# Graph neural network layers over sorted edges, ending in attention layers

A Trainium2 kernel in raw Bass, and a series of changes to it. Each change is traced through the code, then its result is given.

The kernel sorts edge records by counting: VectorE and TensorE compute positions in the `SORTS` loops, ScalarE stages records in `rec_ring`, and Pool scatters them to DRAM with indirect DMAs. Each aggregation pass in `PASSES` then works through groups of `GT` tiles in two ring halves: Pool stages indices in `idx_ring` and gathers table rows into `row_ring`, VectorE builds weighted one-hots in `dw_ring`, and TensorE accumulates their products in PSUM. Between passes VectorE runs the norms, gates and dense epilogues, ScalarE supplies square roots, exponentials and copies, and the sync engine stores each new node table to DRAM. Explicit semaphores with cumulative counts order all of this, for example `tiles_done`, `idx_staged`, `table_written` and `var_ready`/`std_ready`, with targets built from pass and layer counts, from the loop index and bases such as `pass_base`, or from Pool's `group` register.

## The inputs

The reference program's inputs, by name, type and shape:

~~~text
x: float32 [3125, 128]
src: int32 [100000]
dst: int32 [100000]
edge_attr_16: float32 [100000, 16]
edge_type_1000: int32 [100000]
edge_weight: float32 [100000]
L0_gnn_W: float32 [128, 128]
L0_gnn_b: float32 [128]
L1_gnn_W_self: float32 [2, 128, 128]
L1_gnn_W_neigh: float32 [2, 128, 128]
L1_gnn_bias: float32 [2, 128]
L2_gnn_r: float32 [1000, 128]
L2_gnn_gamma: float32 [128]
L2_gnn_beta: float32 [128]
L2_gnn_kernels: float32 [1, 128]
L3_gnn_Ws: float32 [5, 128, 128]
L3_gnn_Wes: float32 [5, 16, 128]
L3_gnn_a_srcs: float32 [5, 128]
L3_gnn_a_dsts: float32 [5, 128]
L3_gnn_a_edges: float32 [5, 128]
L3_gnn_biases: float32 [5, 128]
L3_gnn_mid_ws: float32 [3, 128, 128]
~~~

## The kernel

This version passes the check below. Parts that the changes do not touch are left out, as marked.

~~~python
from contextlib import ExitStack
import math
import numpy as np
import concourse.bass as bass
from concourse import mybir
F32, I32, U32, BF16 = mybir.dt.float32, mybir.dt.int32, mybir.dt.uint32, mybir.dt.bfloat16
ALU = mybir.AluOpType
ACT = mybir.ActivationFunctionType
AX_X = mybir.AxisListType.X
P = 128
D = 128
BIG = 1e38
RW = 12
F_SRC, F_DST, F_TYPE, F_W, F_VALID, F_C = 0, 1, 2, 3, 4, 5
GT = 8
ST = 4
SCAN_C = 7
ALPHA, THETA, ATT_SLOPE, OUT_SLOPE, EPS = 0.2, 0.2, 0.2, 0.01, 1e-5
def ceil_to(x, m):
    return -(-x // m) * m
def build(nc, a, out):
    x_in, W0 = a["x"], a["L0_gnn_W"]
    N = x_in.shape[0]
    E = a["src"].shape[0]
    ED = a["edge_attr_16"].shape[1]
    R = a["L2_gnn_r"].shape[0]
    NL = a["L3_gnn_Ws"].shape[0]
    MID = a["L3_gnn_mid_ws"].shape[0]
    NB = -(-N // P)
    TAIL = N - (NB - 1) * P
    EP = 125
    EC = E // EP
    assert EP * EC == E and EC % (2 * ST) == 0 and EC % GT == 0 and R % EP == 0
    EA_COLS = 100
    EA_CHUNKS = EC // EA_COLS
    ITEMS = E + N
    NT_LOW = ceil_to(EC + NB, 2 * ST)
    NT_HIGH = ceil_to(-(-ITEMS // P), 2 * ST)
    NT_D = ceil_to((ITEMS + NB * (P - 1)) // P, 2 * GT)
    NT_S = ceil_to((E + NB * (P - 1)) // P, 2 * GT)
    NT_A = P * SCAN_C
    assert NT_D + GT <= NT_A and NT_S <= NT_D and NT_HIGH <= NT_D and NT_LOW <= NT_D
    DUMP = NT_D * P
    SPARE = 2 * DUMP
    ROWS = SPARE + 2 * ST
    BLANKS = 8
    BLANK_T = NT_D // BLANKS
    assert BLANK_T * BLANKS == NT_D
    SQ = SCAN_C * P
    BATCHES = [(b, min(4, NB - b)) for b in range(0, NB, 4)]
    NBT = len(BATCHES)
    def scratch(name, shape, dt):
        return nc.dram_tensor(name, shape, dt, kind="Internal").ap()
# ... lines 54 to 61 left out
    SORTS = [(EC, NB, rec_src), (NT_LOW, P, rec_low), (NT_HIGH, NB, rec_dst)]
# ... lines 63 to 65 left out
    PASSES = [("dst", "valid", True, True), ("dst", "w", True, True), ("dst", "w", True, True),
              ("dst", "valid", True, False), ("dst_rel", "valid", False, False),
              ("src", "valid", False, False), ("src_rel", "neg", False, True)]
    PASSES += [("dst", "alpha", True, True)] * NL
    pass_base = [0]
    for kind, _, _, _ in PASSES:
        pass_base.append(pass_base[-1] + (NT_D if kind[:3] == "dst" else NT_S) // GT)
    DENSE = [1, 2, 2] + [1] * (NL + MID)
    dense_t, dense_b = [0], [0]
# ... lines 75 to 77 left out
    def m_rows(l):
        return 3 if l == 0 else 2 + 2 * l
    def m_mid(l):
        return 3 + 2 * l
    SG = NT_D // GT
    with ExitStack() as ctx:
        def sb(name, shape, dt=F32):
            return ctx.enter_context(nc.sbuf_tensor(name, shape, dt))
        def sem(name):
            return ctx.enter_context(nc.semaphore(name))
        ps = ctx.enter_context(nc.psum_tensor("ps", [P, 8, 512], F32))
        psf = ps[:].rearrange("p b c -> p (b c)")
        acc = psf[:, 0:NB * D]
        X = sb("X", [P, NB, D])
        H = sb("H", [P, NB, D])
        AGG = sb("AGG", [P, NB, D])
        TA = sb("TA", [P, NB, D])
        TB = sb("TB", [P, NB, D])
        REC = sb("REC", [P, NT_D, RW])
# ... lines 97 to 108 left out
        node_id = sb("node_id", [P, NB])
        is_node = sb("is_node", [P, NB])
        guard = sb("guard", [1, 1])
        w0 = sb("w0", [P, D])
# ... lines 113 to 115 left out
        w_mid = sb("w_mid", [P, MID, D])
        b0 = sb("b0", [P, D])
        b1 = sb("b1", [P, 2, D])
        gamma = sb("gamma", [P, D])
# ... lines 120 to 125 left out
        firsts = sb("firsts", [P, 3, 3])
        deg_dst = sb("deg_dst", [P, NB])
        deg_src = sb("deg_src", [P, NB])
        rdeg = sb("rdeg", [P, NB])
        rs_dst = sb("rs_dst", [P, NB])
        rs_src = sb("rs_src", [P, NB])
        cnt = sb("cnt", [P, NB])
        col1 = sb("col1", [P, 1])
        base_col = sb("base_col", [P, P])
        base = sb("base", [P, 3, P])
        tiles_of = sb("tiles_of", [P, NB])
        tiles_i = sb("tiles_i", [P, NB], I32)
        tiles_end = sb("tiles_end", [P, 2, NB])
        blk_d = sb("blk_d", [1, NT_A], I32)
        blk_s = sb("blk_s", [1, NT_A], I32)
        smallA = sb("smallA", [P, NB])
        smallB = sb("smallB", [P, NB])
        smallC = sb("smallC", [P, NB])
        bn_tmp = sb("bn_tmp", [P, D])
        vcol = sb("vcol", [P, 1])
        vproj = sb("vproj", [P, NL * ED])
        posf = sb("posf", [P, 2, ST])
        inv = sb("inv", [P, 2, ST])
        pos_ring = sb("pos_ring", [P, 2, ST], U32)
        rec_ring = sb("rec_ring", [P, 2, ST, RW])
        oh_ring = sb("oh_ring", [P, 2, ST, P], BF16)
        oh_shi_t = sb("oh_shi_t", [P, GT, NB], BF16)
        bn_row = sb("bn_row", [P, D])
        t_src = sb("t_src", [P, NT_D], U32)
        t_type = sb("t_type", [P, NT_D], U32)
        t_lo = sb("t_lo", [P, NT_A])
        t_w = sb("t_w", [P, NT_D])
        t_valid = sb("t_valid", [P, NT_D])
        t_c = sb("t_c", [P, NL, NT_D])
        t_srchi = sb("t_srchi", [P, NT_D])
        t_alpha = sb("t_alpha", [P, NT_A])
        idx_ring = sb("idx_ring", [P, 2, GT], U32)
        row_ring = sb("row_ring", [P, 2, GT, D])
        dw_ring = sb("dw_ring", [P, 2, GT, P])
# ... lines 165 to 173 left out
        def scan_view(i):
            return recf[:, i * SQ:(i + 1) * SQ]
# ... lines 176 to 215 left out
        hsg = TB[:, 4, 0:GT]
        idx_of = {"dst": t_src, "dst_rel": t_type, "src": s_dst, "src_rel": s_type}
        wt_of = {("dst", "valid"): t_valid, ("dst", "w"): t_w, ("dst", "alpha"): t_alpha,
                 ("src", "valid"): s_valid, ("src", "neg"): s_neg}
        def tiles_bank(t):
            return psf[:, t * 1024:(t + 1) * 1024].rearrange("p (j c) -> p j c", c=P)
# ... lines 222 to 227 left out
        blank_ready = sem("blank_ready")
        blanked = sem("blanked")
        attr_loaded = [sem(f"attr_loaded{i}") for i in range(2)]
        attr_used = sem("attr_used")
# ... lines 232 to 236 left out
        counts_summed = sem("counts_summed")
        sort_ready = sem("sort_ready")
        onehot_ready = sem("onehot_ready")
        prefix_ready = sem("prefix_ready")
        prefix_read = sem("prefix_read")
        pos_ready = sem("pos_ready")
        rec_staged = sem("rec_staged")
        scattered = [sem(f"scattered{i}") for i in range(2)]
        rec_loaded = sem("rec_loaded")
# ... lines 246 to 252 left out
        neigh_loaded = sem("neigh_loaded")
        var_ready = sem("var_ready")
        std_ready = sem("std_ready")
        table_rows = sem("table_rows")
        table_written = sem("table_written")
        rel_loaded = sem("rel_loaded")
        rel_rows = sem("rel_rows")
        idx_staged = sem("idx_staged")
        landed = [[sem(f"landed{s}_{i}") for i in range(2)] for s in range(2)]
        LANDED_SPLIT = 6
# ... lines 263 to 285 left out
        NCONST = 2
        block = ctx.enter_context(nc.Block())
        @block.sync
        def _(sp):
# ... lines 290 to 327 left out
            def store_table(k, rows):
                sp.wait_ge(table_rows, k + 1)
                sp.dma_start(table.rearrange("(b p) f -> p b f", p=P), rows[:, :, :]).then_inc(table_written, 16)
            store_table(0, AGG)
            store_table(1, H)
# ... lines 333 to 335 left out
            sp.wait_ge(rel_rows, 1)
            sp.dma_start(table_r.rearrange("(p t) d -> p t d", p=EP), relr).then_inc(table_written, 16)
            store_table(3, H)
            for l in range(NL):
                store_table(4 + l, TA)
                first = l * (SG + 1)
                def lo_group(g, h, ready):
                    sp.wait_ge(oht_ready, ready)
                    for s, dram in enumerate((srclo_d, dstlo_d)):
                        sp.dma_start(lo_ring[:, h, s, :],
                                     dram[bass.ds(g * GT * P, GT * P)].partition_broadcast(P)).then_inc(lo_landed[h], 16)
                sp.wait_ge(parts_ready, l + 1)
                with sp.Fori(0, SG // 2) as i:
                    for h in range(2):
                        lo_group(i * 2 + h, h, i * 2 + (first + h + 1))
# ... lines 351 to 356 left out
        def _(act):
            loads = [(w0[:], W0), (w_self[:], a["L1_gnn_W_self"].rearrange("l k d -> k l d")),
                     (w_neigh[:], a["L1_gnn_W_neigh"].rearrange("l k d -> k l d")),
                     (w_gat[:], a["L3_gnn_Ws"].rearrange("l k d -> k l d")),
                     (w_mid[:], a["L3_gnn_mid_ws"].rearrange("l k d -> k l d")),
                     (b0[:], a["L0_gnn_b"].partition_broadcast(P)),
                     (gamma[:], a["L2_gnn_gamma"].partition_broadcast(P)),
                     (beta[:], a["L2_gnn_beta"].partition_broadcast(P)),
                     (kern[:], a["L2_gnn_kernels"].rearrange("o d -> (o d)").partition_broadcast(P)),
                     (b1[:].rearrange("p l d -> p (l d)"), a["L1_gnn_bias"].rearrange("l d -> (l d)").partition_broadcast(P)),
                     (a_src[:].rearrange("p l d -> p (l d)"), a["L3_gnn_a_srcs"].rearrange("l d -> (l d)").partition_broadcast(P)),
                     (a_dst[:].rearrange("p l d -> p (l d)"), a["L3_gnn_a_dsts"].rearrange("l d -> (l d)").partition_broadcast(P)),
                     (b3[:].rearrange("p l d -> p (l d)"), a["L3_gnn_biases"].rearrange("l d -> (l d)").partition_broadcast(P))]
            for k, name in enumerate(("src", "dst", "edge_type_1000")):
                loads.append((firsts_i[:, k, :], a[name][0:3].partition_broadcast(P)))
            for dst, src in loads:
                act.dma_start(dst, src).then_inc(weights_loaded, 16)
            act.wait_ge(blank_ready, 1)
            for rec in (rec_low, rec_dst, rec_src):
                rows = rec[0:DUMP, :].rearrange("(p c t) w -> p c t w", p=P, t=BLANK_T)
                for c in range(BLANKS):
                    act.dma_start(rows[:, c], blank).then_inc(blanked, 16)
            act.preload_act_table(ACT.Copy)
            for k, (nt, _, _) in enumerate(SORTS):
                act.wait_ge(sort_ready, k + 1)
                b = sort_base[k] // 2
                with act.Fori(0, nt // (2 * ST)) as i:
                    for h in range(2):
                        act.wait_ge(scattered[h], i * (16 * ST) + 16 * ST * (b + 1))
                        nc.scalar.copy(rec_ring[:, h], REC[:, bass.ds((i * 2 + h) * ST, ST), :]).then_inc(rec_staged, 1)
            def sqrt_step(k, t):
                act.wait_ge(var_ready, k + 1)
                nc.scalar.activation(t, t, ACT.Sqrt).then_inc(std_ready, 1)
            def copy_turned(m):
                for j in range(DENSE[m] * NBT):
                    t = dense_t[m] + j
                    n = BATCHES[j // DENSE[m]][1] * P
                    act.wait_ge(turned, t + 1)
                    if t >= 2:
                        act.wait_ge(turned_used, t - 1)
                    nc.scalar.copy(xt_ring[:, t % 2, 0:n], ps[:, t % 2, 0:n]).then_inc(turned_copied, 1)
            sqrt_step(0, smallB[:])
            sqrt_step(1, rs_dst[:])
            sqrt_step(2, rs_src[:])
            copy_turned(0)
            sqrt_step(3, smallB[:])
            copy_turned(1)
            copy_turned(2)
            act.wait_ge(gate_in, 1)
            nc.scalar.activation(flat(TA), flat(TA), ACT.Exp, scale=-1.0).then_inc(gate_out, 1)
            sqrt_step(4, smallB[:])
            sqrt_step(5, bn_row[:])
            sqrt_step(6, smallB[:])
            for l in range(NL):
                copy_turned(m_rows(l))
                act.wait_ge(exp_in, l + 1)
                nc.scalar.activation(sc_ex, sc_ex, ACT.Exp).then_inc(exp_out, 1)
                if 1 <= l <= MID:
                    copy_turned(m_mid(l))
        @block.gpsimd
        def _(pool):
            nc.gpsimd.iota(col_i[:], [[1, NT_A]], base=0, channel_multiplier=0).then_inc(iotas, 1)
            nc.gpsimd.iota(pid_i[:], [[0, 1]], base=0, channel_multiplier=1).then_inc(iotas, 1)
            group = pool.alloc_register("group")
            pool.reg_mov(group, 0)
            pool.wait_ge(blanked, 16 * 3 * BLANKS)
            for h in range(2):
                pool.dma_start(rec_low[SPARE + h * ST:SPARE + (h + 1) * ST, :], blank[0:ST, 0, :]).then_inc(scattered[h], 16 * ST)
            for k, (nt, _, rec) in enumerate(SORTS):
                g0 = sort_base[k]
                with pool.Fori(0, nt // (2 * ST)) as i:
                    for h in range(2):
                        pool.reg_add(group, group, 1)
                        pool.wait_ge(sort_ready, k + 1)
                        pool.wait_ge(pos_ready, group)
                        pool.wait_ge(rec_staged, group)
                        for j in range(ST):
                            pool.indirect_dma_start(
                                rec, bass.IndirectOffsetOnAxis(ap=pos_ring[:, h, j:j + 1], axis=0),
                                rec_ring[:, h, j, :], None).then_inc(scattered[h], 16)
            pool.reg_mov(group, 0)
            tables = 0
            for k, (kind, _, clears, _) in enumerate(PASSES):
                if kind == "dst":
                    tables += 1
                    pool.wait_ge(pass_ready, k + 1)
                arrived = landed[k >= LANDED_SPLIT]
                tab = table_r if kind.endswith("rel") else table
                g0 = pass_base[k]
                with pool.Fori(0, (pass_base[k + 1] - g0) // 2) as i:
                    for h in range(2):
                        pool.wait_ge(tiles_done, i * 2 + (g0 + h + 1))
                        nc.gpsimd.tensor_copy(idx_ring[:, h, :], idx_of[kind][:, bass.ds((i * 2 + h) * GT, GT)]).then_inc(idx_staged, 1)
                        pool.reg_add(group, group, 1)
                        pool.wait_ge(table_written, 16 * (tables + (1 if tables > 3 else 0)))
                        pool.wait_ge(idx_staged, group)
                        for j in range(GT):
                            pool.indirect_dma_start(
                                row_ring[:, h, j, :], None, tab,
                                bass.IndirectOffsetOnAxis(ap=idx_ring[:, h, j:j + 1], axis=0)).then_inc(arrived[h], 16)
        @block.tensor
        def _(pe):
            pe.wait_ge(vcol_ready, 1)
            KE = NL * ED
            nc.tensor.transpose(ps[0:P, 7, 0:KE], base_col[0:KE, :], ident[0:KE, 0:KE]).then_inc(vproj_ready, 1)
            nc.tensor.matmul(ps[:, 0, :], ones[:], zeros[:], start=True, stop=False, skip_group_check=True)
            nc.tensor.matmul(ps[:, 1, :], ones[:], zeros[:], start=True, stop=False, skip_group_check=True).then_inc(deg_multiplied, 1)
            with pe.Fori(0, EC // GT) as i:
                pe.wait_ge(deg_onehots, i + 1)
                for j in range(GT):
                    nc.tensor.matmul(ps[:, 0, 0:6 * NB], oh_dlo[:, j, :], oh_dhi[:, j, :, :].rearrange("p l c -> p (l c)"),
# ... lines 468 to 473 left out
            nc.tensor.matmul(ps[:, 3, 0:NB], ones_f[:], cnt[:], start=True, stop=True)
            nc.tensor.matmul(ps[:, 4, 0:NB], ones_f[:], deg_src[:], start=True, stop=True).then_inc(counts_summed, 1)
            pe.wait_ge(counts_ready, 2)
            nc.tensor.transpose(ps[:, 5, 0:P], base_col[:], ident[:]).then_inc(counts_summed, 1)
            for k, (nt, bins, _) in enumerate(SORTS):
                g0 = sort_base[k]
                chain = ps[:, 6, :].rearrange("p (j c) -> p j c", c=P)[:, :, 0:bins]
                pe.wait_ge(sort_ready, k + 1)
                nc.tensor.matmul(chain, ident[:], base[:, k:k + 1, 0:bins].to_broadcast([P, ST, bins]),
                                 start=True, stop=False, skip_group_check=True)
                with pe.Fori(0, nt // (2 * ST)) as i:
                    for h in range(2):
                        oh = oh_ring[:, h, :, 0:bins]
                        pe.wait_ge(onehot_ready, i * 2 + (g0 + h + 1 + k))
                        for j in range(ST - 1):
                            nc.tensor.matmul(chain[:, j + 1:ST], ones[:], oh[:, j:j + 1].to_broadcast([P, ST - 1 - j, bins]),
                                             start=False, stop=False, skip_group_check=True)
                        nc.tensor.matmul(chain, before[:], oh, start=False, stop=False,
                                         skip_group_check=True).then_inc(prefix_ready, 1)
                        pe.wait_ge(prefix_read, i * 2 + (g0 + h + 1))
                        for j in range(1, ST):
                            nc.tensor.matmul(chain[:, 0:j], ones[:], oh[:, j:j + 1].to_broadcast([P, j, bins]),
                                             start=False, stop=False, skip_group_check=True)
                        nc.tensor.matmul(chain, not_before[:], oh, start=False, stop=False, skip_group_check=True)
            def to_scan(k, t):
                pe.wait_ge(layout_src, k + 1)
                for c in range(SCAN_C):
                    mm = nc.tensor.transpose(psf[:, 2048 + c * P:2048 + (c + 1) * P], t[:].rearrange("q (p c) -> q c p", c=SCAN_C)[:, c, :], ident[:])
                mm.then_inc(layout_done, 1)
            def to_tiles(k, v):
                pe.wait_ge(layout_src, k + 1)
                for c in range(SCAN_C):
                    mm = nc.tensor.transpose(psf[:, 2048 + c * P:2048 + (c + 1) * P], v[:, c * P:(c + 1) * P], ident[:])
                mm.then_inc(layout_done, 1)
            def carries(k):
                pe.wait_ge(carry_in, 2 * k + 1)
                nc.tensor.transpose(ps[0:1, 6, 0:P], carry_col[:], ident[:]).then_inc(carry_t, 1)
                pe.wait_ge(carry_in, 2 * k + 2)
                nc.tensor.transpose(ps[:, 7, 0:1], row_b[:], ident[0:1, 0:1]).then_inc(carry_t, 1)
# ... lines 513 to 534 left out
            def aggregate(k):
                kind, _, clears, _ = PASSES[k]
                blk = blk_d if kind[:3] == "dst" else blk_s
                g0 = pass_base[k]
                arrived = landed[k >= LANDED_SPLIT]
                first = (g0 - (pass_base[LANDED_SPLIT] if k >= LANDED_SPLIT else 0)) // 2
                if clears:
                    pe.wait_ge(pass_ready, k + 1)
                    for q in range(7):
                        nc.tensor.matmul(ps[:, q, :], ones[:], zeros[:], start=True, stop=False, skip_group_check=True)
                with pe.Fori(0, (pass_base[k + 1] - g0) // 2) as i:
                    for h in range(2):
                        blocks = [pe.value_load(blk[0:1, bass.ds((i * 2 + h) * GT + j, 1)], min_val=0, max_val=NB - 1)
                                  for j in range(GT)]
                        pe.wait_ge(weights_ready, i * 2 + (g0 + h + 1))
                        pe.wait_ge(arrived[h], i * (16 * GT) + 16 * GT * (first + 1))
                        for j in range(GT):
                            mm = nc.tensor.matmul(acc[:, bass.ds(blocks[j] * D, D)], dw_ring[:, h, j, :], row_ring[:, h, j, :],
                                                  start=False, stop=False, skip_group_check=True)
                        mm.then_inc(tiles_done, 1)
            def scores(l):
                pe.wait_ge(parts_ready, l + 1)
                with pe.Fori(0, SG // 2) as i:
                    for h in range(2):
                        blocks = [pe.value_load(blk_d[0:1, bass.ds((i * 2 + h) * GT + j, 1)], min_val=0, max_val=NB - 1)
                                  for j in range(GT)]
                        pe.wait_ge(oht_ready, i * 2 + (l * (SG + 1) + h + 3))
                        pe.wait_ge(score_read, i * 2 + (l * SG + h + 1))
                        pg = tiles_bank(h)
                        for j in range(GT):
# ... lines 565 to 567 left out
                            for part in range(3):
                                mm = nc.tensor.matmul(pg[:, j, NB:NB + 1], oht_ring[:, h, 1, j * P:(j + 1) * P],
                                                      hd_parts[:, part, bass.ds(blocks[j], 1)],
                                                      start=(part == 0), stop=(part == 2))
                        mm.then_inc(score_mm, 1)
# ... lines 573 to 611 left out
        def _(v):
            V = nc.vector
            def bc(t, shape):
                return t.to_broadcast(shape)
# ... lines 616 to 724 left out
            def sort_pass(k):
# ... lines 726 to 728 left out
                def onehot(h, first):
                    return V.tensor_tensor(oh_ring[:, h, :, 0:bins], bc(io, [P, ST, bins]),
                                           bc(key[:, bass.ds(first, ST)].unsqueeze(2), [P, ST, bins]), ALU.is_equal)
                v.drain()
                onehot(0, 0).then_inc(onehot_ready, 1)
                v.drain().then_inc(sort_ready, 1)
                with v.Fori(0, nt // (2 * ST)) as i:
                    for h in range(2):
                        tl = bass.ds((i * 2 + h) * ST, ST)
                        prod = rank_prod[:, :, 0:bins]
                        v.wait_ge(prefix_ready, i * 2 + (g0 + h + 1))
                        V.tensor_tensor(prod, ps[:, 6, :].rearrange("p (j c) -> p j c", c=P)[:, :, 0:bins],
                                        oh_ring[:, h, :, 0:bins], ALU.mult).then_inc(prefix_read, 1)
# ... lines 742 to 746 left out
                        v.drain()
                        v.wait_ge(scattered[h], i * (16 * ST) + 16 * ST * (g0 // 2 + 1))
                        V.tensor_tensor(pos_ring[:, h, :], posf[:, h], inv[:, h], ALU.add).then_inc(pos_ready, 1)
                v.wait_ge(prefix_ready, sort_base[k + 1])
                v.drain()
# ... lines 752 to 757 left out
            V.tensor_copy(key[0:EP, 0:EC], lo_dst)
            V.tensor_scalar(smallA[:], is_node[:], pid_f[:], None, ALU.mult)
            v.drain()
            V.tensor_tensor(smallA[:], smallA[:], is_node[:], ALU.add)
            v.drain()
            V.tensor_scalar(key[:, loops], smallA[:], -1.0, None, ALU.add)
            sort_pass(1)
            v.wait_ge(rec_loaded, 16)
# ... lines 766 to 775 left out
            def low_digits(out_t, n, field, pad_field):
                V.tensor_copy(lo_i[:, 0:n], REC[:, 0:n, field])
                v.drain()
                V.tensor_scalar(lo_i[:, 0:n], lo_i[:, 0:n], P - 1, None, ALU.bitwise_and)
                V.tensor_scalar(t_alpha[:, 0:n], REC[:, 0:n, pad_field], 0.0, -float(2 * P), ALU.is_lt, ALU.mult)
                v.drain()
                V.tensor_tensor(out_t, lo_i[:, 0:n], t_alpha[:, 0:n], ALU.add)
                v.drain()
# ... lines 784 to 805 left out
            f_dst, f_type, f_lo, f_valid, f_neg = s_found
            V.tensor_scalar(f_dst.bitcast(U32), REC[:, 0:NT_S, F_DST], 0.0, None, ALU.max)
            V.tensor_copy(f_type.bitcast(U32), REC[:, 0:NT_S, F_TYPE])
            V.tensor_copy(f_valid, REC[:, 0:NT_S, F_VALID])
# ... lines 810 to 842 left out
            def rows3(t, b=NB):
                return bc(t.unsqueeze(1), [P, b, D])
            def cols3(t):
                return bc(t.unsqueeze(2), [P, NB, D])
            def rsqrt_of(root, square, tmp):
                V.reciprocal(root, root)
                v.drain()
                V.tensor_tensor(tmp, root, root, ALU.mult)
                v.drain()
                V.tensor_tensor(tmp, tmp, square, ALU.mult)
                v.drain()
                V.tensor_scalar(tmp, tmp, -0.5, 1.5, ALU.mult, ALU.add)
                v.drain()
                V.tensor_tensor(root, root, tmp, ALU.mult)
                v.drain()
            def norm(k):
                v.drain()
                V.tensor_reduce(smallB[:], X[:], AX_X, ALU.add)
                v.drain()
                V.tensor_scalar(smallB[:], smallB[:], -1.0 / D, None, ALU.mult)
                v.drain()
                V.tensor_tensor(TA[:], X[:], cols3(smallB[:]), ALU.add)
                v.drain()
                V.tensor_tensor(TB[:], TA[:], TA[:], ALU.mult)
                v.drain()
                V.tensor_reduce(smallA[:], TB[:], AX_X, ALU.add)
                v.drain()
                V.tensor_scalar(smallA[:], smallA[:], 1.0 / D, EPS, ALU.mult, ALU.add)
                v.drain()
                V.tensor_copy(smallB[:], smallA[:]).then_inc(var_ready, 1)
                v.wait_ge(std_ready, k + 1)
                rsqrt_of(smallB[:], smallA[:], smallC[:])
                V.scalar_tensor_tensor(out=H[:], in0=TA[:], scalar=0.0, in1=cols3(smallB[:]), op0=ALU.max, op1=ALU.mult)
                v.drain()
            def weigh(k):
                kind, wt, _, _ = PASSES[k]
                lo = t_lo if kind[:3] == "dst" else s_lo
                w = wt_of[(kind[:3], wt)]
                g0 = pass_base[k]
                with v.Fori(0, (pass_base[k + 1] - g0) // 2) as i:
                    for h in range(2):
                        v.wait_ge(tiles_done, i * 2 + (g0 + h + 1))
                        for j in range(GT):
                            tl = bass.ds((i * 2 + h) * GT + j, 1)
                            last = V.tensor_scalar(dw_ring[:, h, j, :], col_f[:, 0:P], lo[:, tl], w[:, tl],
                                                   ALU.is_equal, ALU.mult)
                        last.then_inc(weights_ready, 1)
            def gather_sum(k0, k1):
                v.drain().then_inc(pass_ready, 1)
                for k in range(k0, k1):
                    if k > k0:
                        v.drain().then_inc(pass_ready, 1)
                    weigh(k)
                v.wait_ge(tiles_done, pass_base[k1] + 2)
            acc3 = acc.rearrange("p (b d) -> p b d", d=D)
            def each_product(m, f):
                for q, (b, n) in enumerate(BATCHES):
                    u = dense_b[m] + q
                    v.wait_ge(turned_used, dense_t[m] + (q + 1) * DENSE[m])
                    f(ps[:, 2 + u % 2, 0:n * D].rearrange("p (j d) -> p j d", d=D), slice(b, b + n), n)
                    v.drain().then_inc(dense_read, 1)
            v.wait_ge(x_loaded, 32)
            norm(0)
            v.sem_inc(var_ready, 2)
            v.wait_ge(std_ready, 3)
            V.tensor_scalar(smallA[:], deg_dst[:], 1.0, None, ALU.max)
            V.tensor_scalar(smallB[:], deg_src[:], 1.0, None, ALU.max)
            v.drain()
            rsqrt_of(rs_dst[:], smallA[:], smallC[:])
            rsqrt_of(rs_src[:], smallB[:], smallC[:])
            V.tensor_tensor(AGG[:], H[:], cols3(rs_src[:]), ALU.mult).then_inc(table_rows, 1)
            gather_sum(0, 1)
            V.tensor_tensor(AGG[:], acc3, cols3(rs_dst[:]), ALU.mult)
            v.drain().then_inc(dense_src, 1)
            def gcn(prod, blocks, n):
                V.tensor_tensor(TA[:, blocks, :], prod, rows3(b0[:], n), ALU.add)
                v.drain()
                V.scalar_tensor_tensor(out=X[:, blocks, :], in0=TA[:, blocks, :], scalar=0.0, in1=X[:, blocks, :],
                                       op0=ALU.max, op1=ALU.add)
            each_product(0, gcn)
            norm(3)
            v.drain().then_inc(table_rows, 1)
            gather_sum(1, 2)
            V.tensor_tensor(AGG[:], acc3, cols3(rdeg[:]), ALU.mult)
            v.drain().then_inc(dense_src, 1)
            def sage_relu(prod, blocks, n):
                V.tensor_tensor(TA[:, blocks, :], prod, rows3(b1[:, 0], n), ALU.add)
                v.drain()
                V.tensor_scalar(TA[:, blocks, :], TA[:, blocks, :], 0.0, None, ALU.max)
            each_product(1, sage_relu)
            v.drain().then_inc(table_rows, 1)
            gather_sum(2, 3)
            V.tensor_tensor(AGG[:], acc3, cols3(rdeg[:]), ALU.mult)
            v.drain().then_inc(dense_src, 1)
            def sage_gate(prod, blocks, n):
                V.tensor_tensor(TB[:, blocks, :], prod, rows3(b1[:, 1], n), ALU.add)
            each_product(2, sage_gate)
            V.tensor_scalar(TA[:], TB[:], -80.0, None, ALU.max).then_inc(gate_in, 1)
            v.wait_ge(gate_out, 1)
            V.tensor_scalar(TA[:], TA[:], 1.0, None, ALU.add)
            v.drain()
            V.reciprocal(TA[:], TA[:])
            v.drain()
            V.tensor_tensor(X[:], X[:], TA[:], ALU.add)
            norm(4)
            V.tensor_tensor(H[:], H[:], cols3(is_node[:]), ALU.mult)
            v.drain().then_inc(bn_src, 1)
            v.wait_ge(bn_sum, 1)
            V.tensor_scalar(bn_row[:], ps[:, 7, 0:D], -1.0 / N, None, ALU.mult)
            v.drain()
            V.tensor_tensor(TA[:], H[:], rows3(bn_row[:]), ALU.add)
            v.drain()
            V.tensor_tensor(TA[:], TA[:], cols3(is_node[:]), ALU.mult)
            v.drain()
            V.tensor_tensor(TB[:], TA[:], TA[:], ALU.mult)
            v.drain().then_inc(bn_src, 1)
            v.wait_ge(bn_sum, 2)
            V.tensor_scalar(b0[:], ps[:, 7, 0:D], 1.0 / N, EPS, ALU.mult, ALU.add)
            v.drain()
            V.tensor_copy(bn_row[:], b0[:]).then_inc(var_ready, 1)
            v.wait_ge(std_ready, 6)
            rsqrt_of(bn_row[:], b0[:], bn_tmp[:])
            V.tensor_tensor(bn_row[:], bn_row[:], gamma[:], ALU.mult)
            v.drain()
            V.tensor_tensor(TA[:], TA[:], rows3(bn_row[:]), ALU.mult)
            v.drain()
            V.tensor_tensor(TA[:], TA[:], rows3(beta[:]), ALU.add)
            v.drain()
            V.tensor_tensor(H[:], TA[:], rows3(kern[:]), ALU.mult)
            v.wait_ge(rel_loaded, 16)
            V.tensor_tensor(relr, relr, bc(kern[0:EP].unsqueeze(1), [EP, R // EP, D]), ALU.mult).then_inc(rel_rows, 1)
            v.drain().then_inc(table_rows, 1)
            V.tensor_copy(firsts[:], firsts_i[:])
            V.memset(cnt[:], 1.0)
            for k in range(3):
                v.drain()
                V.tensor_tensor(col1[:], firsts[:, k, 0:1], firsts[:, k, 2:3], ALU.not_equal)
                for e in (0, 2):
                    v.drain()
                    V.tensor_scalar(smallA[:], node_id[:], firsts[:, k, e:e + 1], col1[:], ALU.is_equal, ALU.mult)
                    v.drain()
                    V.tensor_tensor(cnt[:], cnt[:], smallA[:], ALU.add)
            v.drain()
            V.reciprocal(cnt[:], cnt[:])
            gather_sum(3, 7)
            V.tensor_tensor(AGG[:], acc3, H[:], ALU.add)
            v.drain()
            V.tensor_tensor(AGG[:], AGG[:], cols3(cnt[:]), ALU.mult)
            v.drain()
            V.tensor_tensor(X[:], X[:], AGG[:], ALU.add)
# ... lines 993 to 996 left out
            def take_rows(prod, blocks, n):
                V.tensor_copy(TA[:, blocks, :], prod)
            def split(parts, hs):
                V.tensor_copy(parts[:, 0, :], hs)
                for q in (0, 1):
                    v.drain()
                    V.tensor_tensor(hs, hs, parts[:, q, :], ALU.subtract)
                    v.drain()
                    V.tensor_copy(parts[:, q + 1, :], hs)
            def carry(k, keep_row, col, op0, op1, start, back):
# ... lines 1007 to 1011 left out
                v.drain()
                r = slice(None, None, -1) if back else slice(None)
                V.tensor_tensor_scan(carry_row[:, 1:P + 1][:, r], keep_row[:, r], row_a[:, r], start, op0, op1)
                v.drain()
                V.tensor_copy(row_b[:], carry_row[:, 2:P + 2] if back else carry_row[:, 0:P])
                v.drain().then_inc(carry_in, 1)
                v.wait_ge(carry_t, 2 * k + 2)
# ... lines 1019 to 1034 left out
            for l in range(NL):
                each_product(m_rows(l), take_rows)
                v.drain().then_inc(table_rows, 1)
                for av, small, parts in ((a_src, smallA, hs_parts), (a_dst, smallB, hd_parts)):
                    V.tensor_tensor(TB[:], TA[:], rows3(av[:, l]), ALU.mult)
                    v.drain()
# ... lines 1041 to 1045 left out
                def turn(h, landed_at):
                    v.wait_ge(lo_landed[h], landed_at)
                    for s in range(2):
                        last = V.tensor_scalar(oht_ring[:, h, s, :], lo_ring[:, h, s, :], pid_f[:], None, ALU.is_equal)
                    return last
                half0, half1 = SG // 2 + 1, SG // 2
                v.wait_ge(score_mm, n0 + 1)
                turn(0, 32 * (l * half0 + 1)).then_inc(oht_ready, 1)
                with v.Fori(0, SG // 2) as i:
                    for h in range(2):
                        g = i * 2 + h
                        tl = bass.ds(g * GT, GT)
                        v.wait_ge(score_mm, g + (n0 + 2))
                        if h == 0:
                            turn(1, i * 32 + 32 * (l * half1 + 1)).then_inc(oht_ready, 1)
                        else:
                            turn(0, i * 32 + 32 * (l * half0 + 2)).then_inc(oht_ready, 1)
                        V.tensor_tensor(oh_hi, bc(col_f[:, 0:NB].unsqueeze(1), [P, GT, NB]),
# ... lines 1064 to 1075 left out
                v.drain()
                V.scalar_tensor_tensor(out=t_alpha[:], in0=t_alpha[:], scalar=ATT_SLOPE, in1=t_alpha[:], op0=ALU.mult, op1=ALU.max)
                v.drain().then_inc(layout_src, 1)
                v.wait_ge(layout_done, lay + 1)
# ... lines 1080 to 1104 left out
                    def mid(prod, blocks, n):
                        V.tensor_scalar(TA[:, blocks, :], prod, keep, None, ALU.mult)
                        v.drain()
                        V.scalar_tensor_tensor(out=TA[:, blocks, :], in0=AGG[:, blocks, :], scalar=1.0 - keep,
                                               in1=TA[:, blocks, :], op0=ALU.mult, op1=ALU.add)
# ... lines 1110 to 1115 left out
_INS = ["x", "src", "dst", "edge_attr_16", "edge_type_1000", "edge_weight", "L0_gnn_W", "L0_gnn_b", "L1_gnn_W_self",
        "L1_gnn_W_neigh", "L1_gnn_bias", "L2_gnn_r", "L2_gnn_gamma", "L2_gnn_beta", "L2_gnn_kernels", "L3_gnn_Ws",
        "L3_gnn_Wes", "L3_gnn_a_srcs", "L3_gnn_a_dsts", "L3_gnn_a_edges", "L3_gnn_biases", "L3_gnn_mid_ws"]
def kernel(**inputs):
# ... lines 1120 to 1123 left out
    for name in _INS:
        arr = np.ascontiguousarray(inputs[name])
        arrays[f"in_{name}"] = arr
        args[name] = nc.dram_tensor(f"in_{name}", arr.shape, mybir.dt.from_np(arr.dtype), kind="ExternalInput").ap()
    out = nc.dram_tensor("out_x", inputs["x"].shape, F32, kind="ExternalOutput").ap()
# ... lines 1129 to 1132 left out
~~~

## The check

Each version is built for the chip and then run in the instruction-level simulator with its race detector on. The run must end, and the outputs must be finite and agree with the reference within bounds. A version can fail by a data race (a PSUM bank conflict among them), a semaphore race, a deadlock, NaN or inf, wrong values, a read of memory that it has not written, or a refusal by the build. The simulator fills memory that was never written with NaN and refuses most reads of bytes that still belong to an earlier tile.

## Change 1, to the kernel above

~~~diff
--- before.py
+++ after.py
@@ -434,7 +434,6 @@
                             pool.indirect_dma_start(
                                 rec, bass.IndirectOffsetOnAxis(ap=pos_ring[:, h, j:j + 1], axis=0),
                                 rec_ring[:, h, j, :], None).then_inc(scattered[h], 16)
-            pool.reg_mov(group, 0)
             tables = 0
             for k, (kind, _, clears, _) in enumerate(PASSES):
                 if kind == "dst":
@@ -447,9 +446,8 @@
                     for h in range(2):
                         pool.wait_ge(tiles_done, i * 2 + (g0 + h + 1))
                         nc.gpsimd.tensor_copy(idx_ring[:, h, :], idx_of[kind][:, bass.ds((i * 2 + h) * GT, GT)]).then_inc(idx_staged, 1)
-                        pool.reg_add(group, group, 1)
                         pool.wait_ge(table_written, 16 * (tables + (1 if tables > 3 else 0)))
-                        pool.wait_ge(idx_staged, group)
+                        pool.wait_ge(idx_staged, i * 2 + (g0 + h + 1))
                         for j in range(GT):
                             pool.indirect_dma_start(
                                 row_ring[:, h, j, :], None, tab,
~~~

The Pool gather loop's wait on `idx_staged` now takes its target from `pass_base` and the loop index instead of the `group` register, which is no longer reset or advanced there. Two things are to be checked: whether `i * 2 + (g0 + h + 1)` equals the count of `idx_staged` increments through that group's copy in every pass, and whether nothing after the sort loops reads `group`.

`NT_D` and `NT_S` both come from `ceil_to(..., 2 * GT)`, so a pass has an even number of groups, and `(pass_base[k + 1] - g0) // 2` trips of two halves visit each one once. Pool's `tensor_copy` adds 1 to `idx_staged` per group. The total before pass k is `pass_base[k]`, which is `g0`, and the copy of trip i, half h brings it to g0 + 2i + h + 1: 1, 2, 3, 4 in the first pass. The new target is that number, and it is also what `group` held after its reset and one `reg_add` per group. The wait therefore still opens only when this group's own copy has completed, before `indirect_dma_start` reads `idx_ring[:, h, j:j + 1]`.

`group` is set to 0 at the top of the Pool program and advanced by `reg_add` in the sort loops, where the waits on `pos_ready` and `rec_staged` read it. Those lines are untouched and run first. The gather loop ends the Pool program, and none of its waits now reads the register, so the deleted reset and add feed nothing.

Verdict: it passes the check.

Result: the version passed the check.

## Change 2, on top of change 1

~~~diff
--- before.py
+++ after.py
@@ -140,8 +140,6 @@
         blk_s = sb("blk_s", [1, NT_A], I32)
         smallA = sb("smallA", [P, NB])
         smallB = sb("smallB", [P, NB])
-        smallC = sb("smallC", [P, NB])
-        bn_tmp = sb("bn_tmp", [P, D])
         vcol = sb("vcol", [P, 1])
         vproj = sb("vproj", [P, NL * ED])
         posf = sb("posf", [P, 2, ST])
@@ -395,18 +393,18 @@
                     if t >= 2:
                         act.wait_ge(turned_used, t - 1)
                     nc.scalar.copy(xt_ring[:, t % 2, 0:n], ps[:, t % 2, 0:n]).then_inc(turned_copied, 1)
-            sqrt_step(0, smallB[:])
+            sqrt_step(0, smallA[:])
             sqrt_step(1, rs_dst[:])
             sqrt_step(2, rs_src[:])
             copy_turned(0)
-            sqrt_step(3, smallB[:])
+            sqrt_step(3, smallA[:])
             copy_turned(1)
             copy_turned(2)
             act.wait_ge(gate_in, 1)
             nc.scalar.activation(flat(TA), flat(TA), ACT.Exp, scale=-1.0).then_inc(gate_out, 1)
-            sqrt_step(4, smallB[:])
+            sqrt_step(4, smallA[:])
             sqrt_step(5, bn_row[:])
-            sqrt_step(6, smallB[:])
+            sqrt_step(6, smallA[:])
             for l in range(NL):
                 copy_turned(m_rows(l))
                 act.wait_ge(exp_in, l + 1)
@@ -417,8 +415,6 @@
         def _(pool):
             nc.gpsimd.iota(col_i[:], [[1, NT_A]], base=0, channel_multiplier=0).then_inc(iotas, 1)
             nc.gpsimd.iota(pid_i[:], [[0, 1]], base=0, channel_multiplier=1).then_inc(iotas, 1)
-            group = pool.alloc_register("group")
-            pool.reg_mov(group, 0)
             pool.wait_ge(blanked, 16 * 3 * BLANKS)
             for h in range(2):
                 pool.dma_start(rec_low[SPARE + h * ST:SPARE + (h + 1) * ST, :], blank[0:ST, 0, :]).then_inc(scattered[h], 16 * ST)
@@ -426,10 +422,9 @@
                 g0 = sort_base[k]
                 with pool.Fori(0, nt // (2 * ST)) as i:
                     for h in range(2):
-                        pool.reg_add(group, group, 1)
-                        pool.wait_ge(sort_ready, k + 1)
-                        pool.wait_ge(pos_ready, group)
-                        pool.wait_ge(rec_staged, group)
+                        pool.wait_ge(pos_ready, i * 2 + (g0 + h + 1))
+                        pool.wait_ge(rec_staged, i * 2 + (g0 + h + 1))
+                        pool.wait_ge(blanked, 16 * 3 * BLANKS)
                         for j in range(ST):
                             pool.indirect_dma_start(
                                 rec, bass.IndirectOffsetOnAxis(ap=pos_ring[:, h, j:j + 1], axis=0),
@@ -865,11 +860,10 @@
                 v.drain()
                 V.tensor_reduce(smallA[:], TB[:], AX_X, ALU.add)
                 v.drain()
-                V.tensor_scalar(smallA[:], smallA[:], 1.0 / D, EPS, ALU.mult, ALU.add)
-                v.drain()
-                V.tensor_copy(smallB[:], smallA[:]).then_inc(var_ready, 1)
+                V.tensor_scalar(smallA[:], smallA[:], 1.0 / D, EPS, ALU.mult, ALU.add).then_inc(var_ready, 1)
                 v.wait_ge(std_ready, k + 1)
-                rsqrt_of(smallB[:], smallA[:], smallC[:])
+                V.reciprocal(smallB[:], smallA[:])
+                v.drain()
                 V.scalar_tensor_tensor(out=H[:], in0=TA[:], scalar=0.0, in1=cols3(smallB[:]), op0=ALU.max, op1=ALU.mult)
                 v.drain()
             def weigh(k):
@@ -903,11 +897,9 @@
             norm(0)
             v.sem_inc(var_ready, 2)
             v.wait_ge(std_ready, 3)
-            V.tensor_scalar(smallA[:], deg_dst[:], 1.0, None, ALU.max)
-            V.tensor_scalar(smallB[:], deg_src[:], 1.0, None, ALU.max)
-            v.drain()
-            rsqrt_of(rs_dst[:], smallA[:], smallC[:])
-            rsqrt_of(rs_src[:], smallB[:], smallC[:])
+            V.reciprocal(rs_dst[:], rs_dst[:])
+            V.reciprocal(rs_src[:], rs_src[:])
+            v.drain()
             V.tensor_tensor(AGG[:], H[:], cols3(rs_src[:]), ALU.mult).then_inc(table_rows, 1)
             gather_sum(0, 1)
             V.tensor_tensor(AGG[:], acc3, cols3(rs_dst[:]), ALU.mult)
@@ -943,7 +935,6 @@
             v.drain()
             V.tensor_tensor(X[:], X[:], TA[:], ALU.add)
             norm(4)
-            V.tensor_tensor(H[:], H[:], cols3(is_node[:]), ALU.mult)
             v.drain().then_inc(bn_src, 1)
             v.wait_ge(bn_sum, 1)
             V.tensor_scalar(bn_row[:], ps[:, 7, 0:D], -1.0 / N, None, ALU.mult)
@@ -955,11 +946,10 @@
             V.tensor_tensor(TB[:], TA[:], TA[:], ALU.mult)
             v.drain().then_inc(bn_src, 1)
             v.wait_ge(bn_sum, 2)
-            V.tensor_scalar(b0[:], ps[:, 7, 0:D], 1.0 / N, EPS, ALU.mult, ALU.add)
-            v.drain()
-            V.tensor_copy(bn_row[:], b0[:]).then_inc(var_ready, 1)
+            V.tensor_scalar(bn_row[:], ps[:, 7, 0:D], 1.0 / N, EPS, ALU.mult, ALU.add).then_inc(var_ready, 1)
             v.wait_ge(std_ready, 6)
-            rsqrt_of(bn_row[:], b0[:], bn_tmp[:])
+            V.reciprocal(bn_row[:], bn_row[:])
+            v.drain()
             V.tensor_tensor(bn_row[:], bn_row[:], gamma[:], ALU.mult)
             v.drain()
             V.tensor_tensor(TA[:], TA[:], rows3(bn_row[:]), ALU.mult)
~~~

The change drops the Newton refinement in `norm` and the other inverse roots, takes square roots in place, removes the `is_node` multiply on `H`, and rewrites Pool's sort waits. Two things are to be checked: whether `H` is zero in rows beyond `N` when the sum behind `bn_sum` reads it, and whether ACT `Sqrt` plus `V.reciprocal` alone stays within the output bounds.

`gcn` adds `rows3(b0[:], n)` to every block on all 128 partitions and adds the positive part to `X`, with no `is_node` factor. `sage_gate` adds `b1[:, 1]` in the same way, and the gate built from it is added to the whole of `X`. The last `P` − `TAIL` rows of block `NB` − 1 therefore carry bias terms that differ by column. `norm(4)` centres such a row and divides by its own deviation, so `max` with 0 leaves positive entries of `H` there. The deleted multiply by `cols3(is_node[:])` stood between this and `bn_src`.

`bn_row` is then the sum times `-1.0 / N`: the sum includes the extra rows while the divisor counts only N. The mask on `TA` comes after that mean has been added to the real rows. The variance is taken around the same wrong mean, and the neighbour gathers sum the offset over every edge.

The root itself is consistent: ACT roots `smallA` in place and `V.reciprocal` fills `smallB`. The Trainium skill's ScalarE page measures sqrt at up to 58 ULP on [1,2), about 7e-6. The batch mean is what makes the output wrong.

Verdict: it gives wrong values.

Result: the version gave wrong values.

~~~text
output 0 (3125, 128): relative error 5.661e-01 (under 2e-2 is asked for); farthest at (1701, 9): -2989.967529296875 for 18011.44921875
~~~

## Change 3, on top of change 1

~~~diff
--- before.py
+++ after.py
@@ -417,8 +417,8 @@
         def _(pool):
             nc.gpsimd.iota(col_i[:], [[1, NT_A]], base=0, channel_multiplier=0).then_inc(iotas, 1)
             nc.gpsimd.iota(pid_i[:], [[0, 1]], base=0, channel_multiplier=1).then_inc(iotas, 1)
-            group = pool.alloc_register("group")
-            pool.reg_mov(group, 0)
+            groups = pool.alloc_register("groups")
+            pool.reg_mov(groups, 0)
             pool.wait_ge(blanked, 16 * 3 * BLANKS)
             for h in range(2):
                 pool.dma_start(rec_low[SPARE + h * ST:SPARE + (h + 1) * ST, :], blank[0:ST, 0, :]).then_inc(scattered[h], 16 * ST)
@@ -426,10 +426,9 @@
                 g0 = sort_base[k]
                 with pool.Fori(0, nt // (2 * ST)) as i:
                     for h in range(2):
-                        pool.reg_add(group, group, 1)
-                        pool.wait_ge(sort_ready, k + 1)
-                        pool.wait_ge(pos_ready, group)
-                        pool.wait_ge(rec_staged, group)
+                        pool.wait_ge(pos_ready, i * 2 + (g0 + h + 1))
+                        pool.wait_ge(rec_staged, i * 2 + (g0 + h + 1))
+                        pool.reg_add(groups, groups, 1)
                         for j in range(ST):
                             pool.indirect_dma_start(
                                 rec, bass.IndirectOffsetOnAxis(ap=pos_ring[:, h, j:j + 1], axis=0),
@@ -438,6 +437,7 @@
             for k, (kind, _, clears, _) in enumerate(PASSES):
                 if kind == "dst":
                     tables += 1
+                    pool.wait_ge(table_written, 16 * (tables + (1 if tables > 3 else 0)))
                     pool.wait_ge(pass_ready, k + 1)
                 arrived = landed[k >= LANDED_SPLIT]
                 tab = table_r if kind.endswith("rel") else table
@@ -446,8 +446,8 @@
                     for h in range(2):
                         pool.wait_ge(tiles_done, i * 2 + (g0 + h + 1))
                         nc.gpsimd.tensor_copy(idx_ring[:, h, :], idx_of[kind][:, bass.ds((i * 2 + h) * GT, GT)]).then_inc(idx_staged, 1)
-                        pool.wait_ge(table_written, 16 * (tables + (1 if tables > 3 else 0)))
                         pool.wait_ge(idx_staged, i * 2 + (g0 + h + 1))
+                        pool.reg_add(groups, groups, 1)
                         for j in range(GT):
                             pool.indirect_dma_start(
                                 row_ring[:, h, j, :], None, tab,
~~~

Pool's sort waits take loop-index targets and lose `sort_ready`, the `table_written` wait moves from each gather group to the start of each `dst` pass, and the register becomes a `groups` counter. Two things are to be checked: whether `pos_ready` and `rec_staged` alone order each scatter after everything `sort_ready` covered, and whether one `table_written` wait covers every later gather, `dst_rel`, `src` and `src_rel` included.

On VectorE, `v.drain().then_inc(sort_ready, 1)` stands before the loop whose `tensor_tensor` into `pos_ring` increments `pos_ready` once per group. ACT itself waits for `sort_ready` at k + 1 before its copies increment `rec_staged`. Earlier sorts contribute `sort_base[k]` counts, so a target of `i * 2 + (g0 + h + 1)` is reached only by this sort's own group, and both producers are then past `sort_ready`. The target equals the old register's value, one step per group. `blanked` is still waited for ahead of the loops.

`tables` is 1, 2, 3 for the first three passes, giving 16, 32, 48, and 4 at pass 3, giving 80. Passes 4 to 6 leave `tables` at 4, so their old in-group target was also 80. Pool passed that value before pass 3, and the DMA increments only raise it. Each later `dst` pass waits afresh for 16 more. The stores need `table_rows` and `rel_rows`, which VectorE raises before the matching `pass_ready`, so the earlier wait closes no circle.

`groups` is only set to 0 and advanced; no wait or address takes it.

Verdict: it passes the check.

Result: the version passed the check.

## Change 4, on top of change 3

~~~diff
--- before.py
+++ after.py
@@ -417,8 +417,6 @@
         def _(pool):
             nc.gpsimd.iota(col_i[:], [[1, NT_A]], base=0, channel_multiplier=0).then_inc(iotas, 1)
             nc.gpsimd.iota(pid_i[:], [[0, 1]], base=0, channel_multiplier=1).then_inc(iotas, 1)
-            groups = pool.alloc_register("groups")
-            pool.reg_mov(groups, 0)
             pool.wait_ge(blanked, 16 * 3 * BLANKS)
             for h in range(2):
                 pool.dma_start(rec_low[SPARE + h * ST:SPARE + (h + 1) * ST, :], blank[0:ST, 0, :]).then_inc(scattered[h], 16 * ST)
@@ -426,9 +424,9 @@
                 g0 = sort_base[k]
                 with pool.Fori(0, nt // (2 * ST)) as i:
                     for h in range(2):
+                        pool.wait_ge(blanked, 16 * 3 * BLANKS)
                         pool.wait_ge(pos_ready, i * 2 + (g0 + h + 1))
                         pool.wait_ge(rec_staged, i * 2 + (g0 + h + 1))
-                        pool.reg_add(groups, groups, 1)
                         for j in range(ST):
                             pool.indirect_dma_start(
                                 rec, bass.IndirectOffsetOnAxis(ap=pos_ring[:, h, j:j + 1], axis=0),
@@ -437,7 +435,6 @@
             for k, (kind, _, clears, _) in enumerate(PASSES):
                 if kind == "dst":
                     tables += 1
-                    pool.wait_ge(table_written, 16 * (tables + (1 if tables > 3 else 0)))
                     pool.wait_ge(pass_ready, k + 1)
                 arrived = landed[k >= LANDED_SPLIT]
                 tab = table_r if kind.endswith("rel") else table
@@ -446,8 +443,8 @@
                     for h in range(2):
                         pool.wait_ge(tiles_done, i * 2 + (g0 + h + 1))
                         nc.gpsimd.tensor_copy(idx_ring[:, h, :], idx_of[kind][:, bass.ds((i * 2 + h) * GT, GT)]).then_inc(idx_staged, 1)
+                        pool.wait_ge(table_written, 16 * (tables + (1 if tables > 3 else 0)))
                         pool.wait_ge(idx_staged, i * 2 + (g0 + h + 1))
-                        pool.reg_add(groups, groups, 1)
                         for j in range(GT):
                             pool.indirect_dma_start(
                                 row_ring[:, h, j, :], None, tab,
~~~

The change deletes the `groups` register, adds a `blanked` wait to each sort group on Pool, and moves the `table_written` wait from the start of `dst` passes into each gather group. Two things are to be checked: whether `blanked` stays at `16 * 3 * BLANKS` or above through all sort loops, and whether the in-loop `table_written` target covers the table each pass reads, `table_r` included.

ACT issues 3 × `BLANKS` = 24 blanking DMAs, each with `.then_inc(blanked, 16)`, for a total of 384. Pool waits for `16 * 3 * BLANKS` = 384 ahead of the sort loops, and increments only raise the count. Each in-loop wait thus finds 384 and passes at once, with no producer left to depend on. The waits on `pos_ready` and `rec_staged` keep their targets. The deleted `groups` was only moved to 0 and advanced, and neither a wait nor an address took it.

The `table_written` wait now stands in each group ahead of `indirect_dma_start`, so every gather still follows it. Passes 0, 1 and 2 need 16, 32 and 48. Passes 3 to 6 have `tables` = 4 and need 80: stores 0 to 3 are four steps of 16, and the `table_r` store, issued before `store_table(3, H)`, is the fifth. `store_table(4 + l, TA)` for l = 0 waits for a fifth `table_rows`, which VectorE gives after `gather_sum(3, 7)`, so no sixth store can fill the 80 in their place. Attention pass l has `tables` = 5 + l and needs 16 × (6 + l), again one step for `table_r` and one per table.

Verdict: it passes the check.

Result: the version passed the check.

## Change 5, on top of change 3

~~~diff
--- before.py
+++ after.py
@@ -395,11 +395,11 @@
                     if t >= 2:
                         act.wait_ge(turned_used, t - 1)
                     nc.scalar.copy(xt_ring[:, t % 2, 0:n], ps[:, t % 2, 0:n]).then_inc(turned_copied, 1)
-            sqrt_step(0, smallB[:])
+            sqrt_step(0, smallA[:])
             sqrt_step(1, rs_dst[:])
             sqrt_step(2, rs_src[:])
             copy_turned(0)
-            sqrt_step(3, smallB[:])
+            sqrt_step(3, smallA[:])
             copy_turned(1)
             copy_turned(2)
             act.wait_ge(gate_in, 1)
@@ -417,8 +417,6 @@
         def _(pool):
             nc.gpsimd.iota(col_i[:], [[1, NT_A]], base=0, channel_multiplier=0).then_inc(iotas, 1)
             nc.gpsimd.iota(pid_i[:], [[0, 1]], base=0, channel_multiplier=1).then_inc(iotas, 1)
-            groups = pool.alloc_register("groups")
-            pool.reg_mov(groups, 0)
             pool.wait_ge(blanked, 16 * 3 * BLANKS)
             for h in range(2):
                 pool.dma_start(rec_low[SPARE + h * ST:SPARE + (h + 1) * ST, :], blank[0:ST, 0, :]).then_inc(scattered[h], 16 * ST)
@@ -426,9 +424,9 @@
                 g0 = sort_base[k]
                 with pool.Fori(0, nt // (2 * ST)) as i:
                     for h in range(2):
+                        pool.wait_ge(blanked, 16 * 3 * BLANKS)
                         pool.wait_ge(pos_ready, i * 2 + (g0 + h + 1))
                         pool.wait_ge(rec_staged, i * 2 + (g0 + h + 1))
-                        pool.reg_add(groups, groups, 1)
                         for j in range(ST):
                             pool.indirect_dma_start(
                                 rec, bass.IndirectOffsetOnAxis(ap=pos_ring[:, h, j:j + 1], axis=0),
@@ -437,7 +435,6 @@
             for k, (kind, _, clears, _) in enumerate(PASSES):
                 if kind == "dst":
                     tables += 1
-                    pool.wait_ge(table_written, 16 * (tables + (1 if tables > 3 else 0)))
                     pool.wait_ge(pass_ready, k + 1)
                 arrived = landed[k >= LANDED_SPLIT]
                 tab = table_r if kind.endswith("rel") else table
@@ -446,8 +443,8 @@
                     for h in range(2):
                         pool.wait_ge(tiles_done, i * 2 + (g0 + h + 1))
                         nc.gpsimd.tensor_copy(idx_ring[:, h, :], idx_of[kind][:, bass.ds((i * 2 + h) * GT, GT)]).then_inc(idx_staged, 1)
+                        pool.wait_ge(table_written, 16 * (tables + (1 if tables > 3 else 0)))
                         pool.wait_ge(idx_staged, i * 2 + (g0 + h + 1))
-                        pool.reg_add(groups, groups, 1)
                         for j in range(GT):
                             pool.indirect_dma_start(
                                 row_ring[:, h, j, :], None, tab,
~~~

The change points `sqrt_step(0)` and `sqrt_step(3)` at `smallA`, deletes the `groups` register, waits on `blanked` in each sort group, and moves the `table_written` wait into each gather group. Two things are to be checked: whether `smallB` holds the root and `smallA` the variance when `norm` calls `rsqrt_of`, and whether the `table_written` target covers the table each pass reads.

In `norm` the variance v is left in `smallA` and copied by `V.tensor_copy(smallB[:], smallA[:]).then_inc(var_ready, 1)`. For k = 0 and 3 ACT now roots `smallA` in place, so after `std_ready` the tiles are swapped: `smallB` is v and `smallA` is √v. `rsqrt_of(smallB[:], smallA[:], smallC[:])` takes `smallB` as the root and `smallA` as the square. It forms 1/v, then 1/v² · √v, and ends with (1/v)(1.5 − 0.5·v^−1.5) instead of v^−0.5. At v = 1 the two agree. At v = 2 the result is 0.662 for 0.707, at v = 4 it is 0.359 for 0.5, and at v = 0.5 it is 0.172 for 1.414. The semaphores still order every access, so nothing is raised. `H` is scaled wrongly row by row, enters tables 0 and 1, and spreads to neighbours through the gathers.

The `table_written` wait stands ahead of every gather's `indirect_dma_start`, with 16, 32 and 48 for passes 0 to 2 and 80 for passes 3 to 6, `table_r` included, so that place holds. `blanked` has reached 384 before the sorts, and `groups` fed nothing. The outputs are wrong through the two norms.

Verdict: it gives wrong values.

Result: the version gave wrong values.

~~~text
output 0 (3125, 128): relative error 2.203e-01 (under 2e-2 is asked for); farthest at (907, 9): -3852.72607421875 for 17193.865234375
~~~
